# A change to a kernel

A Trainium2 kernel in raw Bass. Each change is traced through the code before it is run; then its result is given, and at the end why.

## The inputs

The reference program's inputs, by name, type and shape:

~~~text
L0_attn_x: float32 [32, 256, 128]
L0_attn_conv_w: float32 [4, 1, 128]
L0_attn_conv_b: float32 [128]
L0_attn_Wp: float32 [128, 128]
L0_attn_bp: float32 [128]
L0_attn_Ws: float32 [128, 64]
L0_attn_bs: float32 [64]
L0_attn_A_log: float32 [64]
L0_attn_dt_log: float32 [64]
L0_attn_Wo: float32 [64, 128]
L0_attn_bo: float32 [128]
L0_ffn_Wr: float32 [128, 64]
L0_ffn_br: float32 [64]
L0_ffn_Wup: float32 [64, 128, 32]
L0_ffn_bup: float32 [64, 32]
L0_ffn_Wgate: float32 [64, 128, 32]
L0_ffn_bgate: float32 [64, 32]
L0_ffn_Wdown: float32 [64, 32, 128]
L0_ffn_bdown: float32 [64, 128]
L0_c: float32 [32, 128]
L0_wmod: float32 [128, 768]
~~~

## The kernel

This version passes the check below. Parts that the changes do not touch are left out, as marked.

~~~python
from contextlib import ExitStack
import concourse.bass as bass
from concourse import mybir
F32 = mybir.dt.float32
F16 = mybir.dt.float16
I32 = mybir.dt.int32
ALU = mybir.AluOpType
ACT = mybir.ActivationFunctionType
AX = mybir.AxisListType
P = 128
CONSTS = ["ident", "ones", "same_half", "before", "from_half0", "shift_up", "pair_sum", "rank"]
CLAMP = 30.0
W_SCALE = 32.0
FS_SCALE = 4096.0
class Chain:
    def __init__(self, eng, sem, start=0):
        self.eng, self.sem, self.n = eng, sem, start
    def add(self, ins):
        ins.then_inc(self.sem, 1)
        self.n = self.n + 1
    def then_wait(self, ins):
        self.add(ins)
        self.eng.wait_ge(self.sem, self.n)
def wait_pairs(eng, sem, n):
    if not isinstance(n, int) or n > 0:
        eng.wait_ge(sem, n)
def adaln_kernel(nc, x, Wp, Ws, Wo, Wr, br, Wup, Wgate, Wdown, bdown, c, wmod, params, consts, sel_const, out):
    B, L, D = x.shape
    N = Ws.shape[1]
    E = Wr.shape[1]
    H = Wup.shape[1] // E
    TAPS = params.shape[1] - 6 - 2 * (E * H // P)
    PAIRS = B // 2
    PT = 2 * L
# ... lines 35 to 40 stand in the diff
    NG = HALF // G
    EPS = 1e-5
    PAD = TAPS - 1
    ROW = L + PAD
    with ExitStack() as ctx:
        def sb(name, shape, dt=F32):
            return ctx.enter_context(nc.sbuf_tensor(name, shape, dt))
        def sem(name):
            return ctx.enter_context(nc.semaphore(name))
        bank = [ctx.enter_context(nc.psum_tensor(f"bank{k}", [P, 512], F32)) for k in range(8)]
        xres = sb("xres", [P, PAIRS * PT])
# ... lines 52 to 58 stand in the diff
        down_hi, down_lo = sb("down_hi", [P, CH * P], F16), sb("down_lo", [P, CH * P], F16)
        mod = sb("mod", [P, 6, B])
        ga_bo = sb("ga_bo", [P, B])
        sort_a, sort_b, sort_c = sb("sort_a", [P, HALF]), sb("sort_b", [P, HALF]), sb("sort_c", [P, HALF])
        wtap = sb("wtap", [P, TAPS, 2 * N])
        wp_sb, ws_sb = sb("wp_sb", [P, 2 * N]), sb("ws_sb", [P, N])
# ... lines 65 to 72 left out
        ssm = sb("ssm", [P, 24])
        c_sb, cs_sb, cT = sb("c_sb", [B, D]), sb("cs_sb", [B, D]), sb("cT", [P, B])
        tmp6 = sb("tmp6", [P, 3, 2 * B])
        bias_p = sb("bias_p", [P, 2])
        decay_row = sb("decay_row", [P, L])
        tick = sb("tick", [P, 2])
        stat, mv = sb("stat", [P, 2, TILES, 6]), sb("mv", [P, 2, TILES, 2])
        rstd = sb("rstd", [P, 2, 5, TILES])
        s1_buf = [sort_c[:, 6 * D + k * PT:6 * D + (k + 1) * PT] for k in range(6)]
# ... lines 82 to 100 stand in the diff
            k = CONSTS.index(name)
# ... lines 102 to 109 stand in the diff
        biasp_done, setup_step, prep_done, ssm_step, ssm_done = (
            sem(n) for n in ("biasp_done", "setup_step", "prep_done", "ssm_step", "ssm_done"))
# ... lines 112 to 119 stand in the diff
            sem(n) for n in ("tr3_done", "h2_ready", "split_step", "split_done", "router_done"))
        sm_step, shifted, exp_done, norm_done, sc_ready, tr4_done, s_ready = (
            sem(n) for n in ("sm_step", "shifted", "exp_done", "norm_done", "sc_ready", "tr4_done", "s_ready"))
        sort_step, swap_in, route_step, cnt_ready, cnt_summed = (
# ... lines 124 to 129 stand in the diff
            sem(n) for n in ("up_done", "gate_done", "fsb_done", "silu_done", "gated", "weighted", "hi_ready",
                             "lo_ready", "down_done"))
        out_done, o_ready, tr5_done, fin_ready, stored = (
            sem(n) for n in ("out_done", "o_ready", "tr5_done", "fin_ready", "stored"))
        x_view = x.rearrange("(h j) (s p) d -> j h p s d", h=2, p=P)
        out_view = out.rearrange("(h j) (s p) d -> j h p s d", h=2, p=P)
        def pair_cols(t, i, w=PT):
            return t[:, bass.ds(i * w, w)]
# ... lines 138 to 155 left out
        MERGE = []
        j = HALF // 2
        while j >= G:
            MERGE.append((apart, j))
            j //= 2
# ... lines 161 to 166 stand in the diff
            def load(dst, src):
                sp_eng.dma_start(dst, src).then_inc(params_in, 16)
            load(cst[:], consts)
            load(c_sb[:], c)
            load(sort_c[:, 0:6 * D], wmod)
# ... lines 172 to 189 left out
            for piece in range(2):
                cut = slice(piece * HALF // 2, (piece + 1) * HALF // 2)
# ... lines 192 to 205 left out
        t1_ps, proj_ps, u_ps, o_ps, t2_ps, t3_ps, lg_ps, t4_ps = bank
        @block.gpsimd
        def _(pool):
            zeros = Chain(pool, zeroed)
            for t in (wo_a[N:P, :], wo_b[0:N, :], bd_a[E:P, :], bd_b[0:E, :], hT[:]):
                zeros.then_wait(nc.gpsimd.memset(t, 0.0))
            steps = Chain(pool, wsplit_step)
# ... lines 213 to 215 left out
            for raw_k, (w, hi, lo) in enumerate(raw):
                steps.then_wait(nc.gpsimd.tensor_scalar(w, w, W_SCALE, None, ALU.mult))
                steps.then_wait(nc.gpsimd.tensor_copy(hi[:], w))
                nc.gpsimd.tensor_tensor(lo[:], w, hi[:], ALU.subtract).then_inc(wsplit_done, 1)
                pool.wait_ge(wsplit_done, raw_k + 1)
            with pool.Fori(0, PAIRS) as i:
                pool.wait_ge(h2_ready, i + 1)
                nc.gpsimd.tensor_copy(pair_cols(h2_hi, i), h2[:]).then_inc(split_step, 1)
                pool.wait_ge(split_step, i + 1)
# ... lines 225 to 230 stand in the diff
            setup = Chain(dve, setup_step)
            dve.wait_ge(params_in, N_PARAMS)
            for k in range(TAPS):
                setup.add(V.tensor_scalar(wtap[:, k, :], wp_sb[:], conv_sb[:, k:k + 1], None, ALU.mult))
            setup.add(V.tensor_scalar(ssm[:, 4:6], ssm_in[:, 1:3], CLAMP, None, ALU.min))
            V.tensor_scalar(ssm[:, 6:8], ssm_in[:, 1:3], CLAMP, 0.0, ALU.subtract, ALU.max).then_inc(ssm_step, 1)
            dve.wait_ge(ssm_done, 2)
            dve.wait_ge(ssm_step, 1)
            setup.then_wait(V.tensor_tensor(ssm[:, 12:14], ssm[:, 6:8], ssm[:, 10:12], ALU.add))
            setup.then_wait(V.tensor_tensor(ssm[:, 14:15], ssm[:, 12:13], ssm[:, 13:14], ALU.mult))
            setup.then_wait(V.tensor_scalar(ssm[:, 15:16], ssm[:, 14:15], -1.0, 1.0, ALU.mult, ALU.add))
# ... lines 242 to 266 left out
            def stats(i, which):
                v = pair_cols(xres, i).rearrange("p (t d) -> p t d", d=D)
                steps = Chain(dve, stat_step[which], i * TILES)
# ... lines 270 to 274 left out
                for t in range(TILES):
                    last = V.bn_aggr(mv[:, which, t, :], stat[:, which, t, :])
                last.then_inc(mv_ready[which], 1)
            def stats1(i):
                dve.wait_ge(x_in, 32 * i + 32)
                stats(i, 0)
            def norm(i, which, xn, xn_read):
                v = pair_cols(xres, i).rearrange("p (t d) -> p t d", d=D)
                r, var = rstd[:, which], mv[:, which, :, 1]
                dve.wait_ge(rs_ready[which], i + 1)
                steps = Chain(dve, norm_step[which], i * 4)
                steps.then_wait(V.tensor_tensor(r[:, 2, :], r[:, 1, :], r[:, 1, :], ALU.mult))
                steps.then_wait(V.scalar_tensor_tensor(r[:, 3, :], var, EPS, r[:, 2, :], ALU.add, ALU.mult))
                steps.then_wait(V.tensor_scalar(r[:, 2, :], r[:, 3, :], -0.5, 1.5, ALU.mult, ALU.add))
                steps.then_wait(V.tensor_tensor(r[:, 4, :], r[:, 1, :], r[:, 2, :], ALU.mult))
                wait_pairs(dve, xn_read, i)
                for t in range(TILES):
                    last = V.tensor_scalar(xn[:, t, :], v[:, t, :], mv[:, which, t, 0:1], r[:, 4, t:t + 1],
                                           ALU.subtract, ALU.mult)
                last.then_inc(xn_ready[which], 1)
            def clamp(i):
                dve.wait_ge(proj_done, i + 1)
                V.tensor_scalar(tcl[:], proj_ps[:], bias_p[:, 0:1], CLAMP, ALU.add, ALU.min).then_inc(clamped, 1)
            def scan(i):
# ... lines 299 to 306 stand in the diff
            def residual(i):
                dve.wait_ge(tr2_done, i + 1)
                V.tensor_tensor(pair_cols(xres, i), t2_ps[:], pair_cols(xres, i), ALU.add).then_inc(resid_done, 1)
                dve.wait_ge(resid_done, i + 1)
                stats(i, 1)
            def softmax_shift(i):
                dve.wait_ge(router_done, i + 1)
                steps = Chain(dve, sm_step, i * 4)
                steps.then_wait(V.tensor_tensor(lg[:], lg_ps[:, 0:TILES * E].rearrange("p (t e) -> p t e", e=E),
                                                br_row[:].unsqueeze(1).to_broadcast([P, TILES, E]), ALU.add))
                steps.then_wait(V.tensor_reduce(smx[:, 0, :], lg[:], AX.X, ALU.max))
                V.tensor_tensor(lgm[:], lg[:], smx[:, 0, :].unsqueeze(2).to_broadcast([P, TILES, E]),
                                ALU.subtract).then_inc(shifted, 1)
            def softmax_scale(i):
                dve.wait_ge(exp_done, i + 1)
                steps = Chain(dve, sm_step, i * 4 + 2)
                steps.then_wait(V.tensor_reduce(smx[:, 1, :], exl[:], AX.X, ALU.add))
                steps.then_wait(V.reciprocal(smx[:, 2, :], smx[:, 1, :]))
# ... lines 325 to 342 stand in the diff
            def exchange(pair_of, k, src, dst):
                a, b = pair_of(src, k)
                oa, ob = pair_of(dst, k)
                V.tensor_tensor(oa, a, b, ALU.max).then_inc(sort_step, 1)
                V.tensor_tensor(ob, a, b, ALU.min).then_inc(sort_step, 1)
            for m, (pair_of, k) in enumerate(plan):
# ... lines 349 to 351 left out
                src = bufs[m % 2]
            dve.wait_ge(swap_in, 64)
            V.tensor_tensor(merged_in[0:E, :], src[0:E, :], sort_c[0:E, HALF - 1::-1], ALU.max).then_inc(sort_step, 1)
            V.tensor_tensor(merged_in[E:P, :], src[E:P, :], sort_c[E:P, HALF - 1::-1], ALU.min).then_inc(sort_step, 1)
            n += 2
            dve.wait_ge(sort_step, n)
            src, dst = merged_in, src
            for pair_of, k in MERGE:
                exchange(pair_of, k, src, dst)
                n += 2
                dve.wait_ge(sort_step, n)
                src, dst = dst, src
            blocks = src[:].rearrange("p (q g) -> p q g", g=G)
            work = dst
# ... lines 366 to 390 stand in the diff
            route.then_wait(V.tensor_scalar(equal, gsum[:], theta, None, ALU.is_equal, ALU.add, accum_out=rc[:, 3:4]))
            V.tensor_copy(rc[:, 4:6], rc[:, 2:4]).then_inc(tie_ready, 1)
            dve.wait_ge(tie_done, 1)
            route.then_wait(V.tensor_copy(gw[:, 3, :], bank[1][:, 0:NG]))
            route.then_wait(V.tensor_tensor_scan(gw[:, 4, :], gw[:, 3, :], gw[:, 3, :], 0.0, ALU.bypass, ALU.add)
                            if False else
                            V.tensor_tensor_scan(gw[:, 4, :], const("ones")[:, 0:NG], gw[:, 3, :], 0.0, ALU.mult, ALU.add))
            route.then_wait(V.tensor_tensor(gw[:, 4, :], gw[:, 4, :], gw[:, 3, :], ALU.subtract))
            route.then_wait(V.tensor_tensor(gw[:, 4, :], gw[:, 4, :], bank[2][:, 0:NG], ALU.add))
            route.then_wait(V.tensor_copy(rc[:, 6:8], bank[3][:, 0:2]))
            route.then_wait(V.tensor_tensor(rc[:, 12:13], rc[:, 6:7], rc[:, 7:8], ALU.add))
            route.then_wait(V.tensor_scalar(rc[:, 12:13], rc[:, 12:13], -1.0, float(BUDGET), ALU.mult, ALU.add))
            route.then_wait(V.scalar_tensor_tensor(gw[:, 5, :], gw[:, 4, :], rc[:, 12:13], equal, ALU.is_lt, ALU.mult))
            route.then_wait(V.tensor_tensor(gw[:, 5, :], gw[:, 5, :], above, ALU.add))
            V.tensor_reduce(rc[:, 13:14], gw[:, 5, :], AX.X, ALU.add).then_inc(rsum_ready, 1)
            dve.wait_ge(rsum_done, 1)
            route.then_wait(V.tensor_copy(rc[:, 14:15], bank[4][:, 0:1]))
            route.then_wait(V.tensor_scalar(gw[:, 0, :], const("rank"), rc[:, 14:15], 2.0, ALU.is_ge, ALU.mult))
            route.then_wait(V.tensor_tensor(gw[:, 0, :], gw[:, 0, :], gmin[:], ALU.max))
            V.tensor_reduce(rc[:, 8:9], gw[:, 0, :], AX.X, ALU.min).then_inc(vswap_ready, 1)
# ... lines 411 to 436 stand in the diff
                dst = fs2[:, bass.ds((i % 2) * PT, PT)]
# ... lines 438 to 451 stand in the diff
                    dve.wait_ge(gate_done, g + 1)
# ... lines 453 to 477 stand in the diff
            A = nc.scalar.activation
            s.dma_start(sort_a[:, 0:2048], Wup).then_inc(w_in, 16)
            s.dma_start(sort_a[:, 2048:4096], Wgate).then_inc(w_in, 16)
            s.dma_start(sort_b[:, 0:2048], Wdown).then_inc(w_in, 16)
            s.wait_ge(params_in, N_PARAMS)
            A(cs_sb[:], c_sb[:], ACT.Silu).then_inc(c_silu, 1)
            s.preload_act_table_set("natural_log_exp_and_others")
            s.wait_ge(ssm_step, 1)
            A(ssm[:, 8:10], ssm[:, 4:6], ACT.Exp).then_inc(ssm_done, 1)
# ... lines 487 to 489 left out
            def rstd_guess(i, which):
                s.wait_ge(mv_ready[which], i + 1)
                A(rstd[:, which, 0, :], mv[:, which, :, 1], ACT.Ln, bias=eps_c).then_inc(rs_step[which], 1)
                s.wait_ge(rs_step[which], i + 1)
                A(rstd[:, which, 1, :], rstd[:, which, 0, :], ACT.Exp, scale=-0.5).then_inc(rs_ready[which], 1)
            def modulate(dst, src, i, m_scale, m_shift):
                for h in range(2):
                    b = bass.ds(i + h * PAIRS, 1)
                    last = A(dst[h], src[:, h * L:(h + 1) * L], ACT.Identity, bias=m_shift[:, b], scale=m_scale[:, b])
                return last
            def affine1(i):
# ... lines 501 to 516 stand in the diff
                s.wait_ge(gate_step, 2 * i + 2)
                for h in range(2):
                    cut, rows = slice(h * L, (h + 1) * L), slice(h * N, (h + 1) * N)
                    last = A(qd[rows, :], ln_c[N:P, cut], ACT.Exp, scale=-1.0)
                last.then_inc(gates_ready, 1)
            def gate_attention(i):
                s.wait_ge(wo_done, i + 1)
                wait_pairs(s, tr2_done, i)
                modulate([att[:, h * L:(h + 1) * L] for h in range(2)], o_ps, i, mod[:, 2, :], ga_bo[:]).then_inc(att_ready, 1)
            def affine2(i):
                s.wait_ge(tr3_done, i + 1)
                wait_pairs(s, router_done, i)
                wait_pairs(s, split_done, i)
                modulate([h2[:, h * L:(h + 1) * L] for h in range(2)], t3_ps, i, mod[:, 4, :], mod[:, 3, :]).then_inc(h2_ready, 1)
            def softmax_exp(i):
                s.wait_ge(shifted, i + 1)
                A(exl[:], lgm[:], ACT.Exp).then_inc(exp_done, 1)
# ... lines 534 to 551 stand in the diff
                A(dst[0:E, 0:L], fsn[0:E, :], ACT.Copy, scale=FS_SCALE)
                A(dst[0:E, L:PT], fsn[E:P, :], ACT.Copy, scale=FS_SCALE)
                A(fs_h1[E:P, :], fsn[E:P, :], ACT.Copy, scale=FS_SCALE).then_inc(fs_hi_ready, 1)
# ... lines 555 to 561 stand in the diff
                for h in range(2):
                    last = A(oT[:, h * L:(h + 1) * L], bank[6][:, h * L:(h + 1) * L], ACT.Copy,
                             scale=mod[:, 5, bass.ds(i + h * PAIRS, 1)])
                last.then_inc(o_ready, 1)
            def experts(i, first=False, last=False):
                for k in range(CH):
                    g = i * CH + k
                    s.wait_ge(up_done, g + 1)
                    wait_pairs(s, gated, g - 1)
                    A(sl[:, k % 2, :], bank[k % 2][:], ACT.Silu, bias=bup_c[:, k:k + 1],
                      scale=1.0 / W_SCALE).then_inc(silu_done, 1)
                    if not (first and k == 0):
# ... lines 574 to 580 stand in the diff
            with s.Fori(1, PAIRS - 1) as i:
                experts(i)
            experts(PAIRS - 1, last=True)
            high_part(PAIRS * CH - 1, CH - 1)
            gate_experts(PAIRS - 1)
        @block.tensor
        def _(pe):
            M = nc.tensor.matmul
            T = nc.tensor.transpose
# ... lines 590 to 594 left out
            for m in range(6):
                last = M(bank[1][:, m * B:(m + 1) * B], sort_c[:, m * D:(m + 1) * D], cT[:], start=True, stop=True)
            last.then_inc(mod_done, 1)
            pe.wait_ge(prep_done, 1)
            pe.wait_ge(zeroed, 5)
            def turn1(i):
                pe.wait_ge(xn_ready[0], i + 1)
                wait_pairs(pe, h_ready, i)
                for t in range(TILES):
                    last = T(t1_ps[:, t * P:(t + 1) * P], xn1[:, t, :], ident)
# ... lines 605 to 611 stand in the diff
                             start=(k == 0), stop=(k == TAPS - 1))
                last.then_inc(proj_done, 1)
            def attention_out(i):
                pe.wait_ge(y_ready, i + 1)
                wait_pairs(pe, att_ready, i)
                M(o_ps[:, 0:L], wo_a[:], y[:], start=True, stop=True)
                M(o_ps[:, L:PT], wo_b[:], y[:], start=True, stop=True).then_inc(wo_done, 1)
            def turn2(i):
                pe.wait_ge(att_ready, i + 1)
                wait_pairs(pe, resid_done, i)
                for t in range(TILES):
                    last = T(t2_ps[:, t * P:(t + 1) * P], att[:, t * P:(t + 1) * P], ident)
                last.then_inc(tr2_done, 1)
            def turn3(i):
                pe.wait_ge(xn_ready[1], i + 1)
                wait_pairs(pe, h2_ready, i)
                for t in range(TILES):
                    last = T(t3_ps[:, t * P:(t + 1) * P], xn2[:, t, :], ident)
                last.then_inc(tr3_done, 1)
            def router(i):
                pe.wait_ge(h2_ready, i + 1)
                wait_pairs(pe, shifted, i)
                for h in range(2):
                    for p in range(TILES // 2):
                        t, k = h * (TILES // 2) + p, p * 2 + h
                        last = M(lg_ps[:, k * E:(k + 1) * E], h2[:, t * P:(t + 1) * P], wr_sb[:], start=True, stop=True)
                last.then_inc(router_done, 1)
            def turn4(i):
                pe.wait_ge(sc_ready, i + 1)
                wait_pairs(pe, s_ready, i)
# ... lines 642 to 662 stand in the diff
            M(bank[3][:, 0:1], ones, rc[:, 4:5], start=True, stop=True)
            M(bank[3][:, 1:2], const("from_half0"), rc[:, 5:6], start=True, stop=True).then_inc(tie_done, 1)
            pe.wait_ge(rsum_ready, 1)
            M(bank[4][:, 0:1], const("pair_sum"), rc[:, 13:14], start=True, stop=True).then_inc(rsum_done, 1)
            pe.wait_ge(rsum_ready, 2)
            M(bank[4][:, 2:3], const("pair_sum"), rc[:, 18:19], start=True, stop=True)
            M(bank[4][:, 3:4], const("shift_up"), rc[:, 19:20], start=True, stop=True).then_inc(rsum_done, 1)
            pe.wait_ge(split_done, PAIRS)
            pe.wait_ge(wsplit_done, N_WEIGHTS)
# ... lines 672 to 680 stand in the diff
                    wait_pairs(pe, o_ready, i)
                    M(bank[6][:, 0:L], bd_a[:], fsn[:], start=True, stop=False, skip_group_check=True)
                    M(bank[6][:, L:PT], bd_b[:], fsn[:], start=False, stop=False, skip_group_check=True)
                pe.wait_ge(lo_ready, g + 1)
                M(bank[6][:], chunk_w(down_hi, k), act_hi[:, k % 4, :], start=False, stop=False, skip_group_check=True)
                M(bank[6][:], chunk_w(down_lo, k), act_hi[:, k % 4, :], start=False, stop=False, skip_group_check=True)
                last = M(bank[6][:], chunk_w(down_hi, k), act_lo[:, k % 4, :], start=False, stop=(k == CH - 1),
                         skip_group_check=True)
                last.then_inc(down_done, 1)
                if k == CH - 1:
                    pe.wait_ge(down_done, g + 1)
                    pe.sem_inc(out_done, 1)
# ... lines 693 to 699 stand in the diff
            def experts(i, first=False, last=False):
                hi, lo = pair_cols(h2_hi, i), pair_cols(h2_lo, i)
                fs = fs2[:, bass.ds((i % 2) * PT, PT)]
                for k in range(CH):
                    g = i * CH + k
# ... lines 705 to 707 left out
                    M(bank[k % 2][:], chunk_w(up_lo, k), hi, start=False, stop=True).then_inc(up_done, 1)
# ... lines 709 to 711 left out
                    M(bank[2 + k % 2][:], chunk_w(gate_lo, k), hi, start=False, stop=True).then_inc(gate_done, 1)
# ... lines 713 to 715 left out
                    M(bank[4 + k % 2][:], chunk_w(sel, k), fs, start=True, stop=True).then_inc(fsb_done, 1)
                    if k >= 2:
                        down(i, k - 2)
                    elif not first:
# ... lines 720 to 730 stand in the diff
                experts(i)
            experts(PAIRS - 1, last=True)
            down(PAIRS - 1, CH - 2)
            down(PAIRS - 1, CH - 1)
            turn5(PAIRS - 1)
def shape_constants(np):
    p = np.arange(128)
    half, e = p // 64, p % 64
    src, dst = p[:, None], p[None, :]
    same = half[:, None] == half[None, :]
    blocks = [
        src == dst,
        np.ones((128, 128), bool),
        same,
        same & (src < dst),
        (half[:, None] == 0) & (half[None, :] == 1),
        dst == src + 64,
# ... lines 748 to 757 stand in the diff
def kernel(**inputs):
    import numpy as _np
    import concourse.bacc as _bacc
    from concourse import mybir as _mybir
# ... lines 762 to 766 left out
    E, D, H = ffn["Wup"].shape
    A = 128 // H
# ... lines 769 to 780 left out
    cst, sel = shape_constants(_np)
# ... lines 782 to 789 left out
~~~

## The check

Each version is built for the chip and then run in the instruction-level simulator with its race detector on. The run must end, and the outputs must be finite and agree with the reference within bounds. A version can fail by a data race, a semaphore race, a deadlock, NaN or inf, wrong values, a read of memory that it has not written, or a refusal by the build. The simulator fills memory that was never written with NaN and refuses most reads of bytes that still belong to an earlier tile.

## Change 1, to the kernel above

~~~diff
--- before.py
+++ after.py
@@ -35,6 +35,7 @@
     TILES = PT // P
     HALF = PAIRS * L
     CH = E * H // P
+    DIGIT, DIGITS = 7, 10
     EC = P // H
     G = 64
     BUDGET = (B * L // G) * 16
@@ -52,7 +53,7 @@
         scores = sb("scores", [P, HALF])
         h2_hi = sb("h2_hi", [P, PAIRS * PT], F16)
         h2_lo = sb("h2_lo", [P, PAIRS * PT], F16)
-        cst = sb("cst", [P, 7 * P + NG + 4])
+        cst = sb("cst", [P, 7 * P + NG + 10])
         sel = sb("sel", [P, CH * P], F16)
         up_hi, up_lo = sb("up_hi", [P, CH * P], F16), sb("up_lo", [P, CH * P], F16)
         gate_hi, gate_lo = sb("gate_hi", [P, CH * P], F16), sb("gate_lo", [P, CH * P], F16)
@@ -82,19 +83,22 @@
         xn1, xn2 = (v.rearrange("p (t d) -> p t d", d=D) for v in s1_buf[0:2])
         hT = sb("hT", [P, 2, ROW])
         tcl, ex1, ln_c = s1_buf[2:5]
-        sp, over, ub, qd = sb("sp", [P, L]), sb("over", [P, L]), sb("ub", [P, L]), sb("qd", [P, L])
+        sp, over, ub, qd = sb("sp", [P, L]), sb("over", [P, 2 * L]), sb("ub", [P, 2 * L]), sb("qd", [P, L])
         cd, spo, bu, state, y = sb("cd", [P, L]), sb("spo", [P, L]), sb("bu", [P, L]), sb("state", [P, L]), sb("y", [P, L])
         att, h2 = s1_buf[5], sb("h2", [P, PT])
         lg, lgm, exl, sc = (sb(n, [P, TILES, E]) for n in ("lg", "lgm", "exl", "sc"))
         smx = sb("smx", [P, 3, TILES])
         gsum, gmin, gw = sb("gsum", [P, NG]), sb("gmin", [P, NG]), sb("gw", [P, 6, NG])
-        bits = sb("bits", [P, 6], I32)
-        rc = sb("rc", [P, 24])
-        sl, g1, act = (sort_a[:, k * 2 * PT:(k + 1) * 2 * PT].rearrange("p (r t) -> p r t", r=2) for k in range(3))
+        bits = sb("bits", [P, 24], I32)
+        ge = sb("ge", [P, 7, NG])
+        rc = sb("rc", [P, 44])
+        sl, g1 = (sort_a[:, k * 2 * PT:(k + 1) * 2 * PT].rearrange("p (r t) -> p r t", r=2) for k in range(2))
+        act = sort_a[:, 4 * PT:8 * PT].rearrange("p (r t) -> p r t", r=4)
         act_hi, act_lo = (sort_b[:, k * 2 * PT:(k + 1) * 2 * PT].bitcast(F16).rearrange("p (r t) -> p r t", r=4)
                           for k in range(2))
         fs2 = sb("fs2", [P, 2 * PT], F16)
-        fsn, den = sb("fsn", [P, L]), sb("den", [P, 2, L])
+        fsn, eq, cum, kept = (sb(n, [P, L]) for n in ("fsn", "eq", "cum", "kept"))
+        den, rden = sb("den", [P, TILES]), sb("rden", [P, 2 * TILES])
         fs_h1 = sb("fs_h1", [P, L], F16)
         oT = sort_b[:, 4 * PT:5 * PT]
         def const(name):
@@ -102,8 +106,8 @@
             return cst[:, k * P:(k + 1) * P] if name != "rank" else cst[:, k * P:k * P + NG]
         eps_c = cst[:, 7 * P + NG:7 * P + NG + 1]
         one_c = cst[:, 7 * P + NG + 1:7 * P + NG + 2]
-        topbit_c = cst[:, 7 * P + NG + 2:7 * P + NG + 3]
-        expscale_c = cst[:, 7 * P + NG + 3:7 * P + NG + 4]
+        expscale_c = cst[:, 7 * P + NG + 2:7 * P + NG + 3]
+        topdigit_c = cst[:, 7 * P + NG + 3:7 * P + NG + 10]
         ident = const("ident")
         params_in, w_in, br_in, x_in, x_half = (sem(n) for n in ("params_in", "w_in", "br_in", "x_in", "x_half"))
         c_silu, cT_done, cT_copied, mod_done = (sem(n) for n in ("c_silu", "cT_done", "cT_copied", "mod_done"))
@@ -112,8 +116,8 @@
         zeroed, wsplit_step, wsplit_done = sem("zeroed"), sem("wsplit_step"), sem("wsplit_done")
         mv_ready, rs_step, rs_ready = ([sem(f"{n}{k}") for k in (1, 2)] for n in ("mv_ready", "rs_step", "rs_ready"))
         stat_step, norm_step, xn_ready = ([sem(f"{n}{k}") for k in (1, 2)] for n in ("stat_step", "norm_step", "xn_ready"))
-        tr1_done, h_ready, proj_done, clamped, gate_step, gates_ready = (
-            sem(n) for n in ("tr1_done", "h_ready", "proj_done", "clamped", "gate_step", "gates_ready"))
+        tr1_done, h_ready, proj_done, clamped, gate_step, gates_ready, psum_taken = (
+            sem(n) for n in ("tr1_done", "h_ready", "proj_done", "clamped", "gate_step", "gates_ready", "psum_taken"))
         scan_step, y_ready, wo_done, att_ready, tr2_done, resid_done = (
             sem(n) for n in ("scan_step", "y_ready", "wo_done", "att_ready", "tr2_done", "resid_done"))
         tr3_done, h2_ready, split_step, split_done, router_done = (
@@ -124,6 +128,7 @@
             sem(n) for n in ("sort_step", "swap_in", "route_step", "cnt_ready", "cnt_summed"))
         tie_ready, tie_done, rsum_ready, rsum_done, vswap_ready, vswap_in, fs_ready = (
             sem(n) for n in ("tie_ready", "tie_done", "rsum_ready", "rsum_done", "vswap_ready", "vswap_in", "fs_ready"))
+        choose_step, rden_ready = sem("choose_step"), sem("rden_ready")
         den_done, den_step, fsn_ready, fs_hi_ready, fs2_ready = (
             sem(n) for n in ("den_done", "den_step", "fsn_ready", "fs_hi_ready", "fs2_ready"))
         up_done, gate_done, fsb_done, silu_done, gated, weighted, hi_ready, lo_ready, down_done = (
@@ -161,6 +166,18 @@
         SORTED = 2 * len(plan)
         sorted_in = bufs[(len(plan) - 1) % 2]
         merged_in = bufs[len(plan) % 2]
+        DEEPEST = 7
+        def run_pairs(eng, stages):
+            def step(t):
+                for stage, lag in stages:
+                    if not isinstance(t, int) or 0 <= t - lag < PAIRS:
+                        stage(t - lag)
+            for t in range(DEEPEST + 1):
+                step(t)
+            with eng.Fori(DEEPEST + 1, PAIRS) as t:
+                step(t)
+            for t in range(PAIRS, PAIRS + DEEPEST):
+                step(t)
         block = ctx.enter_context(nc.Block())
         @block.sync
         def _(sp_eng):
@@ -225,6 +242,17 @@
                 nc.gpsimd.tensor_tensor(pair_cols(h2_lo, i), h2[:], pair_cols(h2_hi, i),
                                         ALU.subtract).then_inc(split_done, 1)
                 pool.wait_ge(split_done, i + 1)
+            def low_part(g, k):
+                pool.wait_ge(hi_ready, g + 1)
+                wait_pairs(pool, down_done, g - 3)
+                nc.gpsimd.tensor_tensor(act_lo[:, k % 4, :], act[:, k % 4, :], act_hi[:, k % 4, :],
+                                        ALU.subtract).then_inc(lo_ready, 1)
+                pool.wait_ge(lo_ready, g + 1)
+            for k in range(4):
+                low_part(k, k)
+            with pool.Fori(1, PAIRS * CH // 4) as j:
+                for k in range(4):
+                    low_part(j * 4 + k, k)
         @block.vector
         def _(dve):
             V = nc.vector
@@ -299,8 +327,8 @@
                 dve.wait_ge(gates_ready, i + 1)
                 steps = Chain(dve, scan_step, i * 4)
                 steps.add(V.tensor_scalar(cd[:], qd[:], -2.0, 1.0, ALU.mult, ALU.add))
-                steps.then_wait(V.tensor_tensor(spo[:], sp[:], over[:], ALU.add))
-                steps.then_wait(V.tensor_tensor(bu[:], spo[:], ub[:], ALU.mult))
+                steps.then_wait(V.tensor_tensor(spo[:], sp[:], pair_cols(over, i % 2, L), ALU.add))
+                steps.then_wait(V.tensor_tensor(bu[:], spo[:], pair_cols(ub, i % 2, L), ALU.mult))
                 steps.then_wait(V.tensor_tensor_scan(state[:], decay_row[:], bu[:], 0.0, ALU.mult, ALU.add))
                 wait_pairs(dve, wo_done, i)
                 V.tensor_tensor(y[:], cd[:], state[:], ALU.mult).then_inc(y_ready, 1)
@@ -325,18 +353,8 @@
                 wait_pairs(dve, tr4_done, i)
                 V.tensor_tensor(sc[:], exl[:], smx[:, 2, :].unsqueeze(2).to_broadcast([P, TILES, E]),
                                 ALU.mult).then_inc(sc_ready, 1)
-            def step(t):
-                for stage, lag in ((stats1, 0), (scan, 1), (softmax_shift, 2),
-                                   (lambda i: norm(i, 0, xn1, tr1_done), 0), (residual, 1), (softmax_scale, 2),
-                                   (clamp, 0), (lambda i: norm(i, 1, xn2, tr3_done), 1)):
-                    if not isinstance(t, int) or 0 <= t - lag < PAIRS:
-                        stage(t - lag)
-            for t in range(4):
-                step(t)
-            with dve.Fori(4, PAIRS) as t:
-                step(t)
-            for t in range(PAIRS, PAIRS + 2):
-                step(t)
+            run_pairs(dve, ((lambda i: norm(i, 0, xn1, tr1_done), 1), (clamp, 2), (scan, 3), (softmax_scale, 7),
+                            (softmax_shift, 6), (lambda i: norm(i, 1, xn2, tr3_done), 5), (residual, 4), (stats1, 0)))
             dve.wait_ge(s_ready, PAIRS)
             dve.wait_ge(wsplit_done, N_WEIGHTS)
             src, n = scores, 0
@@ -366,25 +384,31 @@
             route = Chain(dve, route_step)
             route.add(V.tensor_reduce(gsum[:], blocks, AX.X, ALU.add))
             route.then_wait(V.tensor_reduce(gmin[:], blocks, AX.X, ALU.min))
-            cur, bit, trial, hit, inc = (bits[:, k:k + 1] for k in range(5))
-            cnt = rc[:, 0:1]
+            cur, bit, inc = (bits[:, k:k + 1] for k in range(3))
+            digit_bits, trials = bits[:, 8:8 + DIGIT], bits[:, 16:16 + DIGIT]
             route.then_wait(V.memset(cur, 0))
-            route.then_wait(V.tensor_copy(bit, topbit_c.bitcast(I32)))
+            route.then_wait(V.tensor_copy(digit_bits, topdigit_c.bitcast(I32)))
+            def search(i, n_trials, shift):
+                tr, db = trials[:, 0:n_trials], digit_bits[:, 0:n_trials]
+                route.then_wait(V.tensor_tensor(tr, db, cur.to_broadcast([P, n_trials]), ALU.bitwise_or))
+                route.then_wait(V.tensor_tensor(ge[:, 0:n_trials, :], gsum[:].unsqueeze(1).to_broadcast([P, n_trials, NG]),
+                                                tr.bitcast(F32).unsqueeze(2).to_broadcast([P, n_trials, NG]), ALU.is_ge))
+                V.tensor_reduce(rc[:, 24:24 + n_trials], ge[:, 0:n_trials, :], AX.X, ALU.add).then_inc(cnt_ready, 1)
+                dve.wait_ge(cnt_summed, i + 1)
+                route.add(V.tensor_scalar(rc[:, 32:32 + n_trials], bank[0][:, 0:n_trials], float(BUDGET) - 0.5, None,
+                                          ALU.is_ge, ALU.add, accum_out=rc[:, 40:41]))
+                dve.wait_ge(route_step, route.n)
+                route.then_wait(V.tensor_tensor(inc, rc[:, 40:41], digit_bits[:, 0:1], ALU.mult))
+                route.then_wait(V.tensor_tensor(cur, cur, inc, ALU.bitwise_or))
+                route.then_wait(V.tensor_scalar(digit_bits, digit_bits, shift, None, ALU.logical_shift_right))
             base = route.n
             PER = 6
-            with dve.Fori(0, 31) as i:
+            with dve.Fori(0, DIGITS) as i:
                 route.n = base + i * PER
-                route.then_wait(V.tensor_tensor(trial, cur, bit, ALU.bitwise_or))
-                route.add(V.tensor_scalar(gw[:, 0, :], gsum[:], trial.bitcast(F32), None, ALU.is_ge, ALU.add,
-                                          accum_out=cnt))
-                dve.wait_ge(route_step, route.n)
-                V.tensor_copy(rc[:, 1:2], cnt).then_inc(cnt_ready, 1)
-                dve.wait_ge(cnt_summed, i + 1)
-                route.then_wait(V.tensor_scalar(hit, bank[0][:, 0:1], float(BUDGET) - 0.5, None, ALU.is_ge))
-                route.then_wait(V.tensor_tensor(inc, hit, bit, ALU.mult))
-                route.then_wait(V.tensor_tensor(cur, cur, inc, ALU.bitwise_or))
-                route.then_wait(V.tensor_scalar(bit, bit, 1, None, ALU.logical_shift_right))
-            route.n = base + 31 * PER
+                search(i, DIGIT, 3)
+            route.n = base + DIGITS * PER
+            route.then_wait(V.memset(digit_bits, 1))
+            search(DIGITS, 1, 0)
             theta = cur.bitcast(F32)
             above, equal = gw[:, 1, :], gw[:, 2, :]
             route.then_wait(V.tensor_scalar(above, gsum[:], theta, None, ALU.is_gt, ALU.add, accum_out=rc[:, 2:3]))
@@ -411,26 +435,34 @@
             dve.wait_ge(vswap_in, 32)
             route.then_wait(V.tensor_tensor(rc[:, 10:11], rc[:, 8:9], rc[:, 9:10], ALU.min))
             thr = rc[:, 10:11]
-            eq, cum, kept = sort_a if work is sort_b else sort_b, work, sort_c
-            route.add(V.tensor_scalar(kept[:], scores[:], thr, None, ALU.is_gt, ALU.add, accum_out=rc[:, 16:17]))
-            route.add(V.tensor_scalar(eq[:], scores[:], thr, None, ALU.is_equal, ALU.add, accum_out=rc[:, 17:18]))
+            route.add(V.tensor_scalar(work[:], scores[:], thr, None, ALU.is_gt, ALU.add, accum_out=rc[:, 16:17]))
+            route.add(V.tensor_scalar(src[:], scores[:], thr, None, ALU.is_equal, ALU.add, accum_out=rc[:, 17:18]))
             dve.wait_ge(route_step, route.n)
             V.tensor_copy(rc[:, 18:20], rc[:, 16:18]).then_inc(rsum_ready, 1)
             dve.wait_ge(rsum_done, 2)
             route.then_wait(V.tensor_copy(rc[:, 20:22], bank[4][:, 2:4]))
-            route.then_wait(V.tensor_scalar(rc[:, 22:23], rc[:, 14:15], float(G), rc[:, 20:21], ALU.mult, ALU.subtract))
-            ones_row = const("ones")[:, 0:1].to_broadcast([P, HALF])
-            route.then_wait(V.tensor_tensor_scan(cum[:], ones_row, eq[:], rc[:, 21:22], ALU.mult, ALU.add))
-            route.then_wait(V.scalar_tensor_tensor(cum[:], cum[:], rc[:, 22:23], eq[:], ALU.is_le, ALU.mult))
-            route.then_wait(V.tensor_tensor(cum[:], cum[:], kept[:], ALU.add))
-            V.tensor_tensor(scores[:], cum[:], scores[:], ALU.mult).then_inc(fs_ready, 1)
+            V.tensor_scalar(rc[:, 22:23], rc[:, 14:15], float(G), rc[:, 20:21], ALU.mult,
+                            ALU.subtract).then_inc(fs_ready, 1)
             dve.wait_ge(fs_ready, 1)
-            def normalise(i):
+            ties_seen, ties_wanted = rc[:, 21:22], rc[:, 22:23]
+            def choose(i):
+                s_i = pair_cols(scores, i, L)
+                steps = Chain(dve, choose_step, i * 5)
+                steps.then_wait(V.tensor_scalar(eq[:], s_i, thr, None, ALU.is_equal))
+                steps.then_wait(V.tensor_tensor_scan(cum[:], const("ones")[:, 0:1].to_broadcast([P, L]), eq[:], ties_seen,
+                                                     ALU.mult, ALU.add))
+                steps.add(V.tensor_copy(ties_seen, cum[:, L - 1:L]))
+                steps.then_wait(V.scalar_tensor_tensor(eq[:], cum[:], ties_wanted, eq[:], ALU.is_le, ALU.mult))
+                steps.then_wait(V.scalar_tensor_tensor(kept[:], s_i, thr, eq[:], ALU.is_gt, ALU.add))
+                if not isinstance(i, int) or i > 0:
+                    dve.wait_ge(down_done, (i - 1) * CH + 1)
+                V.tensor_tensor(fsn[:], kept[:], s_i, ALU.mult).then_inc(fsn_ready, 1)
+            def denominator(i):
                 dve.wait_ge(den_done, i + 1)
-                steps = Chain(dve, den_step, i * 2)
-                steps.then_wait(V.tensor_scalar(den[:, 0, :], bank[7][:, 0:L], 1e-6, None, ALU.add))
-                steps.then_wait(V.reciprocal(den[:, 1, :], den[:, 0, :]))
-                V.tensor_tensor(fsn[:], pair_cols(scores, i, L), den[:, 1, :], ALU.mult).then_inc(fsn_ready, 1)
+                r = pair_cols(rden, i % 2, TILES)
+                steps = Chain(dve, den_step, i * 1)
+                steps.then_wait(V.tensor_scalar(den[:], bank[7][:, 0:TILES], 1e-6, None, ALU.add))
+                V.reciprocal(r, den[:]).then_inc(rden_ready, 1)
             def fs_low(i):
                 dve.wait_ge(fs_hi_ready, i + 1)
                 dve.wait_ge(fsn_ready, i + 1)
@@ -438,14 +470,16 @@
                 V.scalar_tensor_tensor(dst[E:P, 0:L], fsn[0:E, :], FS_SCALE, dst[0:E, 0:L], ALU.mult, ALU.subtract)
                 V.scalar_tensor_tensor(dst[E:P, L:PT], fsn[E:P, :], FS_SCALE, fs_h1[E:P, :], ALU.mult,
                                        ALU.subtract).then_inc(fs2_ready, 1)
-            def low_part(g, k):
-                dve.wait_ge(hi_ready, g + 1)
-                wait_pairs(dve, down_done, g - 3)
-                V.tensor_tensor(act_lo[:, k % 4, :], act[:, k % 2, :], act_hi[:, k % 4, :],
-                                ALU.subtract).then_inc(lo_ready, 1)
             def finish(i):
                 dve.wait_ge(tr5_done, i + 1)
-                V.tensor_tensor(pair_cols(xres, i), bank[7][:], pair_cols(xres, i), ALU.add).then_inc(fin_ready, 1)
+                dve.wait_ge(rden_ready, i + 1)
+                v, r = pair_cols(xres, i), pair_cols(rden, i % 2, TILES)
+                for t in range(TILES):
+                    h, p = t // 2, t % 2
+                    cut = slice(t * P, (t + 1) * P)
+                    last = V.scalar_tensor_tensor(v[:, cut], bank[7][:, cut], r[:, 2 * p + h:2 * p + h + 1], v[:, cut],
+                                                  ALU.mult, ALU.add)
+                last.then_inc(fin_ready, 1)
             def experts(i, first=False, last=False):
                 for k in range(CH):
                     g = i * CH + k
@@ -453,25 +487,26 @@
                     dve.wait_ge(silu_done, g + 1)
                     V.scalar_tensor_tensor(g1[:, k % 2, :], bank[2 + k % 2][:], bgate_c[:, k:k + 1], sl[:, k % 2, :],
                                            ALU.add, ALU.mult).then_inc(gated, 1)
-                    if not (first and k == 0):
-                        low_part(g - 1, (k - 1) % CH)
                     dve.wait_ge(gated, g + 1)
                     dve.wait_ge(fsb_done, g + 1)
-                    V.scalar_tensor_tensor(act[:, k % 2, :], bank[4 + k % 2][:], 1.0 / (W_SCALE * FS_SCALE),
+                    wait_pairs(dve, lo_ready, g - 3)
+                    V.scalar_tensor_tensor(act[:, k % 4, :], bank[4 + k % 2][:], 1.0 / (W_SCALE * FS_SCALE),
                                            g1[:, k % 2, :], ALU.mult, ALU.mult).then_inc(weighted, 1)
                     if k == 4 and not first:
                         finish(i - 1)
-                    if k == 7 and not last:
-                        normalise(i + 1)
+                    if k == 6 and not last:
+                        choose(i + 1)
                     if k == 9 and not last:
+                        denominator(i + 1)
+                    if k == 11 and not last:
                         fs_low(i + 1)
-            normalise(0)
+            choose(0)
             fs_low(0)
+            denominator(0)
             experts(0, first=True)
             with dve.Fori(1, PAIRS - 1) as i:
                 experts(i)
             experts(PAIRS - 1, last=True)
-            low_part(PAIRS * CH - 1, CH - 1)
             finish(PAIRS - 1)
         @block.scalar
         def _(s):
@@ -501,16 +536,23 @@
                 s.wait_ge(tr1_done, i + 1)
                 wait_pairs(s, proj_done, i)
                 modulate([hT[:, h, PAD:ROW] for h in range(2)], t1_ps, i, mod[:, 1, :], mod[:, 0, :]).then_inc(h_ready, 1)
-            def gates(i):
-                s.wait_ge(clamped, i + 1)
-                wait_pairs(s, y_ready, i)
-                A(ex1[:], tcl[:], ACT.Exp, scale=expscale_c).then_inc(gate_step, 1)
+            def take_psum(i):
+                s.wait_ge(proj_done, i + 1)
+                wait_pairs(s, y_ready, i - 1)
                 for h in range(2):
                     cut, rows = slice(h * L, (h + 1) * L), slice(h * N, (h + 1) * N)
-                    A(over[rows, :], proj_ps[0:N, cut], ACT.Relu, bias=bias_p[0:N, 1:2])
-                    A(ub[rows, :], u_ps[0:N, cut], ACT.Identity, bias=ssm[0:N, 16:17], scale=ssm[0:N, 13:14])
+                    A(pair_cols(ub, i % 2, L)[rows, :], u_ps[0:N, cut], ACT.Identity, bias=ssm[0:N, 16:17],
+                      scale=ssm[0:N, 13:14])
+                s.wait_ge(clamped, i + 1)
+                for h in range(2):
+                    cut, rows = slice(h * L, (h + 1) * L), slice(h * N, (h + 1) * N)
+                    last = A(pair_cols(over, i % 2, L)[rows, :], proj_ps[0:N, cut], ACT.Relu, bias=bias_p[0:N, 1:2])
+                last.then_inc(psum_taken, 1)
+            def gates(i):
+                A(ex1[:], tcl[:], ACT.Exp, scale=expscale_c).then_inc(gate_step, 1)
                 s.wait_ge(gate_step, 2 * i + 1)
                 A(ln_c[N:P, :], ex1[N:P, :], ACT.Ln, bias=one_c[N:P, :]).then_inc(gate_step, 1)
+                wait_pairs(s, y_ready, i)
                 for h in range(2):
                     cut, rows = slice(h * L, (h + 1) * L), slice(h * N, (h + 1) * N)
                     A(sp[rows, :], ex1[0:N, cut], ACT.Ln, bias=one_c[0:N, :])
@@ -534,18 +576,9 @@
             def keep_scores(i):
                 s.wait_ge(tr4_done, i + 1)
                 A(pair_cols(scores, i, L), t4_ps[:, 0:L], ACT.Copy).then_inc(s_ready, 1)
-            def step(t):
-                for stage, lag in ((lambda i: rstd_guess(i, 0), 0), (gate_attention, 1), (softmax_exp, 2),
-                                   (affine1, 0), (lambda i: rstd_guess(i, 1), 1), (keep_scores, 2),
-                                   (gates, 0), (affine2, 1)):
-                    if not isinstance(t, int) or 0 <= t - lag < PAIRS:
-                        stage(t - lag)
-            for t in range(4):
-                step(t)
-            with s.Fori(4, PAIRS) as t:
-                step(t)
-            for t in range(PAIRS, PAIRS + 2):
-                step(t)
+            run_pairs(s, ((take_psum, 2), (affine1, 1), (gates, 2), (gate_attention, 3), (softmax_exp, 6),
+                          (keep_scores, 7), (affine2, 5), (lambda i: rstd_guess(i, 1), 4),
+                          (lambda i: rstd_guess(i, 0), 0)))
             def fs_high(i):
                 s.wait_ge(fsn_ready, i + 1)
                 dst = fs2[:, bass.ds((i % 2) * PT, PT)]
@@ -555,7 +588,7 @@
             def high_part(g, k):
                 s.wait_ge(weighted, g + 1)
                 wait_pairs(s, down_done, g - 3)
-                A(act_hi[:, k % 4, :], act[:, k % 2, :], ACT.Copy).then_inc(hi_ready, 1)
+                A(act_hi[:, k % 4, :], act[:, k % 4, :], ACT.Copy).then_inc(hi_ready, 1)
             def gate_experts(i):
                 s.wait_ge(out_done, i + 1)
                 wait_pairs(s, tr5_done, i)
@@ -574,7 +607,7 @@
                         high_part(g - 1, (k - 1) % CH)
                     if k == 2 and not first:
                         gate_experts(i - 1)
-                    if k == 8 and not last:
+                    if k == 9 and not last:
                         fs_high(i + 1)
             fs_high(0)
             experts(0, first=True)
@@ -605,7 +638,7 @@
                 last.then_inc(tr1_done, 1)
             def project(i):
                 pe.wait_ge(h_ready, i + 1)
-                wait_pairs(pe, gates_ready, i)
+                wait_pairs(pe, psum_taken, i)
                 M(u_ps[0:N, :].rearrange("p (h t) -> p h t", h=2), ws_sb[:], hT[:, :, PAD:ROW], start=True, stop=True)
                 for k in range(TAPS):
                     last = M(proj_ps[:].rearrange("p (h t) -> p h t", h=2), wtap[:, k, :], hT[:, :, k:k + L],
@@ -642,21 +675,14 @@
                 for p in range(TILES // 2):
                     last = T(t4_ps[:, p * P:(p + 1) * P], sc[:, 2 * p:2 * p + 2, :].rearrange("p t e -> p (t e)"), ident)
                 last.then_inc(tr4_done, 1)
-            def step(t):
-                for stage, lag in ((attention_out, 1), (turn1, 0), (turn2, 1), (turn4, 2), (project, 0), (turn3, 1),
-                                   (router, 1)):
-                    if not isinstance(t, int) or 0 <= t - lag < PAIRS:
-                        stage(t - lag)
-            for t in range(4):
-                step(t)
-            with pe.Fori(4, PAIRS) as t:
-                step(t)
-            for t in range(PAIRS, PAIRS + 2):
-                step(t)
+            run_pairs(pe, ((turn1, 1), (attention_out, 3), (project, 1), (turn2, 3), (turn4, 7), (turn3, 5),
+                           (router, 5)))
             ones = const("ones")
-            with pe.Fori(0, 31) as i:
+            with pe.Fori(0, DIGITS) as i:
                 pe.wait_ge(cnt_ready, i + 1)
-                M(bank[0][:, 0:1], ones, rc[:, 1:2], start=True, stop=True).then_inc(cnt_summed, 1)
+                M(bank[0][:, 0:DIGIT], ones, rc[:, 24:24 + DIGIT], start=True, stop=True).then_inc(cnt_summed, 1)
+            pe.wait_ge(cnt_ready, DIGITS + 1)
+            M(bank[0][:, 0:1], ones, rc[:, 24:25], start=True, stop=True).then_inc(cnt_summed, 1)
             pe.wait_ge(tie_ready, 1)
             M(bank[1][:, 0:NG], const("same_half"), gw[:, 2, :], start=True, stop=True)
             M(bank[2][:, 0:NG], const("before"), gw[:, 2, :], start=True, stop=True)
@@ -672,9 +698,11 @@
             def chunk_w(t, k):
                 return t[:, k * P:(k + 1) * P]
             def denominators(i):
-                if not isinstance(i, int) or i > 0:
-                    pe.wait_ge(fsn_ready, i)
-                M(bank[7][:, 0:L], const("same_half"), pair_cols(scores, i, L), start=True, stop=True).then_inc(den_done, 1)
+                pe.wait_ge(fsn_ready, i + 1)
+                for p in range(TILES // 2):
+                    last = M(bank[7][:, 2 * p:2 * p + 2], fsn[:, p * P:(p + 1) * P], const("same_half")[:, 0:P:E],
+                             start=True, stop=True)
+                last.then_inc(den_done, 1)
             def down(i, k):
                 g = i * CH + k
                 if k == 0:
@@ -693,7 +721,7 @@
             def turn5(i):
                 pe.wait_ge(o_ready, i + 1)
                 if not isinstance(i, int) or i + 1 < PAIRS:
-                    pe.wait_ge(fsn_ready, i + 2)
+                    pe.wait_ge(rden_ready, i + 2)
                 for t in range(TILES):
                     last = T(bank[7][:, t * P:(t + 1) * P], oT[:, t * P:(t + 1) * P], ident)
                 last.then_inc(tr5_done, 1)
@@ -720,11 +748,10 @@
                         down(i - 1, CH - 2 + k)
                     if k == 3 and not first:
                         turn5(i - 1)
-                    if k == 6 and not last:
+                    if k == 9 and not last:
                         if not first:
                             pe.wait_ge(fin_ready, i)
                         denominators(i + 1)
-            pe.wait_ge(fs_ready, 1)
             denominators(0)
             experts(0, first=True)
             with pe.Fori(1, PAIRS - 1) as i:
@@ -748,10 +775,11 @@
         e[:, None] == e[None, :],
         64 * half[:, None] + np.arange(64)[None, :],
     ]
-    tail = np.zeros((128, 4))
-    tail[:, 0], tail[:, 1], tail[:, 2] = 1e-5, 1.0, 2.0
-    tail[:, 3] = 1.0 + half
-    cst = np.concatenate([np.asarray(b, np.float32) for b in blocks] + [tail.astype(np.float32)], axis=1)
+    tail = np.zeros((128, 3), np.float32)
+    tail[:, 0], tail[:, 1] = 1e-5, 1.0
+    tail[:, 2] = 1.0 + half
+    digit = np.broadcast_to((np.arange(1, 8, dtype=np.int32) << 28).view(np.float32), (128, 7))
+    cst = np.concatenate([np.asarray(b, np.float32) for b in blocks] + [tail, digit], axis=1)
     chunk, a = np.arange(16), np.arange(128) // 32
     sel = e[:, None, None] == (4 * chunk[:, None] + a[None, :])[None]
     return cst.astype(np.float32), sel.reshape(128, 16 * 128).astype(np.float16)
~~~

### Trace

1. Diff, in order.
 - `DIGIT, DIGITS = 7, 10`; `cst` tail goes from 4 to 10 columns.
 - `over` and `ub` become two slots of L; `bits`, `ge`, `rc` grow; `act` gets four slots in `sort_a`; `fsn, eq, cum, kept` are [P, L]; `den`, `rden` are narrow.
 - New semaphores: `psum_taken`, `choose_step`, `rden_ready`.
 - `run_pairs` with `DEEPEST = 7` replaces three `step` loops.
 - `low_part` moves to the Pool engine.
 - `scan` reads slot `i % 2`; stages are regrouped on DVE, ACT and PE.
 - The threshold search takes ten 3-bit digits and one bit.
 - `choose`, `denominator` and a scaled `finish` replace `normalise`.
 - `gates` splits into `take_psum` and `gates`; `project` waits on `psum_taken` instead of `gates_ready`.
 - `denominators`, `turn5` and the constants follow.

2. Sizes. One bank holds PT = 2L = 512 columns, so L = 256 and TILES = 4. The rank block has 64 columns, so NG = 64, HALF = 4096, PAIRS = 16. Growth: `over`, `ub` 2 KiB, `ge` 1792 B, three new L rows 3 KiB, less the old `den` at 2 KiB. The total cannot be formed from the printed lines.

3. Search. Digits start at (1..7)<<28 and shift by 3: 28, 25, ..., 1 after ten trips. `memset(digit_bits, 1)` and `search(DIGITS, 1, 0)` cover bit 0. Counts fall as the trial rises, so the number of hits is the digit; `inc` is at most 7 * 2^28, exact in fp32. Does `PER = 6` agree? Chain increments are tr, ge, accumulate, inc, cur, shift: six. The PE waits `cnt_ready` i+1, and DVE reads bank 0 behind `cnt_summed`; the next write to bank 0 follows the next `cnt_ready`, after that read is waited for. Closed. Constant columns: eps 0, one 1, `1.0 + half` 2, digits 3..9. Matches `expscale_c` and `topdigit_c`.

4. Pipeline order, step t.
 - PE: turn1(t-1), attention_out(t-3), project(t-1), turn2(t-3), turn4(t-7), turn3(t-5), router(t-5).
 - DVE: norm0(t-1), clamp(t-2), scan(t-3), softmax_scale(t-7), softmax_shift(t-6), norm1(t-5), residual(t-4), stats1(t).
 - ACT: take_psum(t-2), affine1(t-1), gates(t-2), gate_attention(t-3), softmax_exp(t-6), keep_scores(t-7), affine2(t-5), rstd1(t-4), rstd0(t).

 Does it deadlock? At t = 8: norm0(7) needs rstd0(7) of step 7; clamp(6) needs project(6) of step 7; take_psum(6) needs clamp(6); affine1(7) needs turn1(7), which needs norm0(7); project(7) needs affine1(7) and take_psum(6). scan(5) needs gates(5) of step 7; attention_out(5) needs scan(5); turn2(5) needs gate_attention(5) and residual(4), whose tr2 is from step 7. No cycle.

5. The new `over`/`ub` slots. take_psum(i) waits `y_ready` i-1, so scan(i-2) has read that slot. `sp` and `qd` are written after `wait_pairs(s, y_ready, i)`. PSUM: clamp(i) reads bank 1; ACT reads bank 1 only after `clamped` i+1; project(i+1) waits `psum_taken` i+1. Closed.

6. What else did the old wait `wait_pairs(pe, gates_ready, i)` protect? `tcl` is one buffer. DVE writes it: `V.tensor_scalar(tcl[:], proj_ps[:], ...)`, guarded only by `dve.wait_ge(proj_done, i + 1)`. ACT reads it: `A(ex1[:], tcl[:], ACT.Exp, ...)` in gates(i). Formerly `proj_done` i+1 implied `gates_ready` i, so gates(i-1) had finished reading. Now it implies only `psum_taken` i, which fires before gates(i-1). Does anything else order clamp(i) after the Exp of gates(i-1)?

7. Middle trip, i = 6, t = 8. DVE runs norm0(7) first, with `dve.wait_ge(rs_ready[which], i + 1)` at 8. That is signalled by rstd0(7), last in ACT step 7; gates(5) lies earlier in that step. The Trainium skill calls the ScalarE queue strict FIFO, and rstd0's waits make it later still. Ordered.

8. Tail, t = 17, i = 15. norm0(16) is out of range and dropped by `0 <= t - lag < PAIRS`. clamp(15) is then the first DVE stage of the step, with only `proj_done` ≥ 16. gates(14) is in ACT step 16, after take_psum(14) and affine1(15). project(15) on the PE in step 16 waits `h_ready` 16 (affine1(15), before gates(14)) and `psum_taken` 15 (take_psum(14), before gates(14)). Its predecessors in that step, turn1(15) and attention_out(13), wait on `xn_ready` 16, `h_ready` 15, `y_ready` 14 and `att_ready` 13, none of which implies gates(14).

9. DVE waits of step 16, searched for one that implies gates(14): norm0(15) has rs_ready 16, from ACT step 15; clamp(14) has proj_done 15; scan(13) has gates_ready 14, which is gates(13); softmax_scale(9) has exp_done 10, from step 15; softmax_shift(10) and norm1(11) rest on step 15; residual(12) rests on turn2(12), step 15. stats1(16) is dropped. The first wait implying gates(14) is scan(14) on `gates_ready` 15, which DVE issues after clamp(15). So the write of `tcl` by clamp(15) and the read by the Exp of gates(14) have no order. The matmuls of project(15) probably give the Exp time to finish, but no semaphore records it.

10. Other single buffers. `exl`: softmax_scale(t-7) precedes softmax_shift(t-6), whose `shifted` releases the next Exp. `lgm`: the shift follows the observed `exp_done`. `mv` and `rstd`: stats1(t) comes after norm0(t-1), residual(t-4) after norm1(t-5). `h2` has `router_done` and `split_done`. All closed.

11. Expert phase. choose(i) makes five chain increments, matching `i * 5`, and writes `fsn` after `down_done` (i-1)*CH+1. bank 7: denominators(i+1) waits `fin_ready` i, and turn5 waits `rden_ready` i+2. `r[2p+h]` matches columns 2p..2p+1. Pool `low_part` reads SBUF only; DVE rewrites `act[:, k % 4, :]` after `lo_ready` g-3. No fault seen.

12. Forecast: the surviving finding is the write-after-read on `tcl` at the drain of the pipeline, clamp(15) against gates(14). It is absent from the middle trips, where norm0's wait orders it by accident, and present in the tail. Since the detector looks for a missing order, a data race is expected; the remaining doubt is whether the detector needs actual overlap.

Verdict before the run: it fails with a data race (chance of passing: 16 in 100).

### Result

The version failed with a data race.

~~~text
RaceCondition: Single-core race (core 0)
WRITE(sort_c) without proper synchronization with prior op READ(sort_c) which is Activation instruction #306, but this WRITE is only synchronized with Activation instructions through #305.
Prior Instruction I-2507 : ACT Activation out=[dt.float32@sort_c_set+2304:[[4096, 128], [1, 512]]] in=[dt.float32@sort_c_set+1792:[[4096, 128], [1, 512]], 0, dt.float32@cst_set+962:[[970, 128], [1, 1]], 0] func=ActivationFunctionType.Exp  update:S[gate_step]++1
Current Instruction I-1010 : DVE TensorScalarPtr wait:S[proj_done]>=16 out=[dt.float32@sort_c_set+1792:[[4096, 128], [1, 512]]] in=[dt.float32@bank1_set:[[512, 128], [1, 512]], dt.float32@bias_p_set:[[2, 128], [1, 1]], 30] op0=AluOpType.add reverse0=False op1=AluOpType.min reverse1=False apply_transpose=False is_tensor_scalar_addr=False is_scalar_tensor_tensor=False is_tensor_tensor_scan=False negate_second_output=False  update:S[clamped]++1
~~~

## Trying a fix

Steps 6, 8 and 9 found it. DVE I-1010, held by `proj_done` at 16, is clamp(15) writing `tcl` in `sort_c`; I-2507, ACT #306, is the Exp of gates(14) reading it, one past the covered #305. `clamp` needs its own wait on `gates_ready` i.

~~~diff
--- before.py
+++ after.py
@@ -323,4 +323,5 @@
             def clamp(i):
                 dve.wait_ge(proj_done, i + 1)
+                wait_pairs(dve, gates_ready, i)
                 V.tensor_scalar(tcl[:], proj_ps[:], bias_p[:, 0:1], CLAMP, ALU.add, ALU.min).then_inc(clamped, 1)
             def scan(i):
~~~

clamp(i) now follows every read in gates(i-1), tail included, and `clamped` passes that order on to ACT before it rewrites `ex1` and `ln_c`. No cycle: gates(i-1) stands in step i+1 and needs DVE work of at most that step, while clamp(i) stands in step i+2. No count or space changes. The remaining risk is a second fault in the threshold search or expert phase, which the stop at clamp(15) may have hidden. Chance of passing: 85 in 100.

The patched version passed the check.

The pass confirms that the order which `clamp` lacked is the fault, though the patched version was not run on a chip. The patch cures it. The wait covers all of gates(i-1), where `tcl` needs just the Exp's own `gate_step`, so "needs its own wait on `gates_ready` i" is too strict. It also orders clamp(15) after the rest of gates(14); for the earlier pairs norm0's wait already gives that order.

## Why change 1 failed

The Trainium skill's page "Trainium Architecture — The Big Picture" gives the deciding rule: engines run in parallel and are ordered against each other only by semaphores. Before the change, `wait_pairs(pe, gates_ready, i)` in `project` gave `clamp` that order through `proj_done`. A chip has the same unordered pair, but whether the matmuls of project(15) always outlast the Exp was not run, so harm there is unclear.

The trace in hindsight. The forecast was right. Steps 6, 8 and 9 decided it, and they hold. Step 9's "probably give the Exp time to finish" is a guess about timing that no run measures. The result settles that the detector reports this pair; whether the two accesses overlapped in time is not shown. The patched version keeps the digit search, the `choose` path and Pool's `low_part`, and it passed with them.

To carry over. When a wait is moved to an earlier signal, list every buffer that the old wait protected and find what still orders each one on every trip, the drain trips included, where a stage whose wait gave the order by accident may be dropped.
